# A change to a kernel

A Trainium2 kernel in Tile for eight cores. Each change is traced through the code before it is run; then its result is given, and at the end why.

## The inputs

From the reference program:

~~~python
kernel_name = 'mk_adaln_ffn_d1_seqx_r4_2a9412'
~~~

The reference program's inputs, by name, type and shape, before any split over the cores:

~~~text
x: bfloat16 [2, 1024, 256]
cond_512: bfloat16 [2, 128]
L0_cond_down_project: bfloat16 [256, 64]
L0_cond_down_gamma: bfloat16 [128, 64]
L0_cond_down_beta: bfloat16 [128, 64]
L0_cond_up_project: bfloat16 [64, 256]
L0_cond_up_gamma: bfloat16 [128, 256]
L0_cond_up_beta: bfloat16 [128, 256]
L0_ffn_w1: bfloat16 [1024, 256]
L0_ffn_b1: bfloat16 [1024]
L0_ffn_w2: bfloat16 [256, 1024]
L0_ffn_b2: bfloat16 [256]
~~~

## The kernel

This version passes the check below.

~~~python
from concourse import mybir
from concourse.libnrt import CoreAddress, get_dma_mask_from_physical, logical_to_physical_core_id
F32 = mybir.dt.float32
BF16 = mybir.dt.bfloat16
F16 = mybir.dt.float16
I16 = mybir.dt.int16
ALU = mybir.AluOpType
ACTF = mybir.ActivationFunctionType
AX = mybir.AxisListType
MAGIC = 1536.0
EPS = 1e-5
AFLOOR = 1e-5 * (1e-5 ** 0.5)
GROUPS = [[range(0, 3), range(3, 7), range(7, 8)], [range(0, 2), range(2, 5), range(5, 7), range(7, 8)]]
HALVES = (1, 2, 3, 4)
CORES = ("core_a", "core_b", "hbm")
def input_shard_spec():
    return {
        "x": ("core_a", ("core_b", "hbm"), None),
        "cond_512": ("core_a", None),
        "L0_ffn_w1": (CORES, None),
        "L0_ffn_w2": (None, CORES),
    }
def engines_to_rank0(base, rank):
    dst = logical_to_physical_core_id(base)
    src = logical_to_physical_core_id(base + rank)
    return CoreAddress.from_physical(dst), get_dma_mask_from_physical(src, dst)
def kernel(tc, ins, outs):
    nc = tc.nc
    out = outs[0]
    with (
        tc.sbuf_pool(name="const", bufs=1) as cp,
        tc.psum_pool(name="ptp", bufs=2) as ptp,
        tc.psum_pool(name="psm", bufs=2) as psm,
        tc.psum_pool(name="ph", bufs=4) as ph,
    ):
        def sb(shape, dt, name):
            return cp.tile(shape, dt, name=name)
        x_sb = sb([128, 2, 256], BF16, "x_sb")
        w1 = sb([128, 256], BF16, "w1")
        w2 = sb([128, 2, 128], BF16, "w2")
        cond = sb([128, 1], BF16, "cond")
        gd = sb([128, 2, 64], BF16, "gd")
        gu = sb([128, 2, 256], BF16, "gu")
        pd = sb([128, 2, 64], BF16, "pd")
        pu = sb([128, 256], BF16, "pu")
        b1 = sb([128, 1024], BF16, "b1")
        b2 = sb([128, 256], BF16, "b2")
        ident = sb([128, 128], BF16, "ident")
        ident16 = sb([128, 128], F16, "ident16")
        avg = sb([128, 128], F32, "avg")
        half = sb([128, 2], F32, "half")
        warm = sb([128, 256], BF16, "warm")
        tiny = sb([128, 2], F32, "tiny")
        condb = sb([128, 128], BF16, "condb")
        cond2 = sb([128, 192], BF16, "cond2")
        wd = sb([128, 2, 128], BF16, "wd")
        dbb = sb([128, 128], BF16, "dbb")
        wu = sb([128, 256], BF16, "wu")
        xT = sb([128, 2, 256], BF16, "xT")
        xs = sb([128, 256], BF16, "xs")
        act = sb([128, 256], BF16, "act")
        junk = sb([128, 256], BF16, "junk")
        part = sb([128, 2], F32, "part")
        parts = [sb([128, 8, 1], F32, f"parts{k}") for k in range(2)]
        mean = sb([128, 6], F32, "mean")
        wr = [sb([128, 256], BF16, f"wr{k}") for k in range(2)]
        wn = [sb([128, 256], BF16, f"wn{k}") for k in range(2)]
        wq = [sb([128, 256], BF16, f"wq{k}") for k in range(2)]
        w1T = sb([128, 8, 2, 128], BF16, "w1T")
        w2T = sb([128, 8, 256], BF16, "w2T")
        every = [[sb([128, len(ranks), 256], BF16, f"every{t}{ranks[0]}") for ranks in GROUPS[t]] for t in range(2)]
        st = [sb([128, 8], F32, f"st{t}") for t in range(2)]
        sg = [sb([128, 8], F32, f"sg{t}") for t in range(2)]
        q16 = [sb([128, 256], F16, f"q16{t}") for t in range(2)]
        qT = [sb([128, 256], BF16, f"qT{t}") for t in range(2)]
        dg = [sb([128, 128], BF16, f"dg{t}") for t in range(2)]
        g = [sb([128, 1026], F32, f"g{t}") for t in range(2)]
        jy = sb([128, 257], F32, "jy")
        jg = sb([128, 1025], F32, "jg")
        g16 = [sb([128, 1024], F16, f"g16{t}") for t in range(2)]
        gT = [sb([128, 1024], BF16, f"gT{t}") for t in range(2)]
        xb = [sb([128, 256], F32, f"xb{t}") for t in range(2)]
        outv = out[:, :, :].rearrange("b (r p t) d -> p (b r) t d", r=4, p=128, t=2)
        with (
            tc.collective(replica_groups=[list(range(8))], sems=12,
                          shared_outs=[parts[0][:], parts[1][:], w1T[:], w2T[:], *(e[:] for pair in every for e in pair)]) as cc,
            tc.manual_schedule(),
        ):
            nc.sync.dma_start(w1[:], ins["L0_ffn_w1"][:, :])
            nc.sync.dma_start(x_sb[:], ins["x"][0].rearrange("(p t) d -> p t d", t=2))
            nc.sync.dma_start(cond[:], ins["cond_512"].rearrange("o c -> c o"))
            nc.sync.dma_start(gd[:, 0, :], ins["L0_cond_down_gamma"][:, :])
            nc.sync.dma_start(pd[:], ins["L0_cond_down_project"].rearrange("(t p) h -> p t h", p=128))
            nc.sync.dma_start(gd[:, 1, :], ins["L0_cond_down_beta"][:, :])
            nc.sync.dma_start(gu[:, 0, :], ins["L0_cond_up_gamma"][:, :])
            nc.sync.dma_start(w2[:], ins["L0_ffn_w2"].rearrange("(t p) f -> p t f", p=128))
            nc.sync.dma_start(b1[:], ins["L0_ffn_b1"][:].unsqueeze(0).to_broadcast([128, 1024]))
            nc.vector.memset(tiny[:], 0.0)
            nc.vector.memset(ident[:], 1.0)
            nc.gpsimd.affine_select(
                out=ident[:], in_=ident[:], compare_op=ALU.is_equal, fill=0.0, base=0,
                pattern=[[-1, 128]], channel_multiplier=1,
            )
            nc.gpsimd.dma_start(gu[:, 1, :], ins["L0_cond_up_beta"][:, :])
            nc.gpsimd.dma_start(pu[0:64, :], ins["L0_cond_up_project"][:, :])
            nc.scalar.activation(tiny[:, 0:1], tiny[:, 1:2], ACTF.Gelu)
            nc.vector.memset(warm[:], 0.0)
            nc.vector.memset(cond2[:], 0.0)
            nc.vector.memset(pu[64:128, :], 1.0)
            nc.vector.memset(avg[:], 0.5 / 262144.0)
            nc.vector.memset(half[:, 0:1], 0.5)
            nc.vector.memset(half[:, 1:2], -0.5)
            for t in range(2):
                nc.vector.memset(g[t][:, 0:1], 32.0 * EPS ** 0.5)
                nc.vector.memset(g[t][:, 1025:1026], AFLOOR)
            pg_g, pg_b, pu_gb, pys = (ph.tile([128, 512], F32, tag="h", name=f"e{i}") for i in range(4))
            py = [psm.tile([128, 512], F32, tag="sm", name=f"py{t}") for t in range(2)]
            for t in range(2):
                nc.vector.memset(py[t][:, 0:1], 16.0 * EPS ** 0.5)
                nc.vector.memset(py[t][:, 257:258], AFLOOR)
            nc.vector.memset(pys[:, 0:1], 16.0 * EPS ** 0.5)
            fill = pg_b
            def filler(n, w=256):
                for _ in range(n):
                    nc.tensor.matmul(fill[:, 256:256 + w], warm[:, 0:128], warm[:, 0:w], start=True, stop=True)
            def sums_out(k):
                inc = cc.remote_dma_broadcast_einops(parts[k][:], part[:, k:k + 1], remote_sem=cc.sems[k], repeat="R p f -> S p R f")
                cc.wait_inc(cc.sems[k], inc, acquire=[parts[k][:]])
            filler(7)
            nc.scalar.activation(junk[:], w1[:], ACTF.Abs, accum_out=part[:, 0:1])
            sums_out(0)
            nc.gpsimd.dma_start(b2[:], ins["L0_ffn_b2"][:].unsqueeze(0).to_broadcast([128, 256]))
            nc.vector.tensor_copy(ident16[:], ident[:])
            ptw = ptp.tile([128, 1024], BF16, tag="tp", name="ptw")
            for c in range(2):
                nc.tensor.transpose(ptw[:, c * 128:(c + 1) * 128], w1[:, c * 128:(c + 1) * 128], ident[:])
            nc.scalar.copy(wr[0][:], ptw[:, 0:256])
            filler(1)
            ptx = ptp.tile([128, 1024], BF16, tag="tp", name="ptx")
            for t in range(2):
                for c in range(2):
                    nc.tensor.transpose(ptx[:, c * 256 + t * 128:c * 256 + t * 128 + 128],
                                        x_sb[:, t, c * 128:(c + 1) * 128], ident[:])
            nc.vector.tensor_copy(condb[:], cond[:].to_broadcast([128, 128]))
            nc.vector.tensor_reduce(mean[:, 0:1], parts[0][:].rearrange("p r o -> p (r o)"), AX.X, ALU.add)
            nc.scalar.copy(cond2[:, 64:128], cond[:].to_broadcast([128, 64]))
            nc.vector.tensor_copy(xT[:].rearrange("p c t -> p (c t)"), ptx[:, 0:512])
            nc.gpsimd.tensor_add(xs[:], xT[:, 0, :], xT[:, 1, :])
            nc.tensor.matmul(py[0][:, 1:257], ident[:], x_sb[:, 0, :], start=True, stop=False)
            nc.tensor.matmul(pg_g[:, 0:64], condb[:], gd[:, 0, :], start=True, stop=True)
            filler(1)
            for c in range(2):
                nc.vector.tensor_mul(wd[:, c, :].rearrange("p (k h) -> p k h", k=2), pd[:, c, :].unsqueeze(1).to_broadcast([128, 2, 64]),
                                     pg_g[:, 0:64].unsqueeze(1).to_broadcast([128, 2, 64]))
            pms = [None, None]
            def sums_in(k):
                pms[k] = ptp.tile([128, 512], F32, tag="tp", name="pm")
                if k:
                    nc.tensor.matmul(pms[k][:, 0:8], avg[:], parts[k][:].rearrange("p r o -> p (r o)"), start=True, stop=True)
                else:
                    nc.tensor.matmul(pms[k][:, 0:1], avg[:], mean[:, 0:1], start=True, stop=True)
            def thresh_sum(k):
                nc.vector.tensor_reduce(mean[:, k:k + 1], pms[k][:, 0:8], AX.X, ALU.add)
            def thresh(k):
                nc.vector.tensor_scalar(mean[:, 2 + k:3 + k], mean[:, 1:2] if k else pms[k][:, 0:1], 0.5 * EPS, None, op0=ALU.max)
            def ternary_a(k):
                nc.vector.tensor_scalar(wn[k][:], wr[k][:], -1.0, mean[:, 2 + k:3 + k], op0=ALU.mult, op1=ALU.is_gt)
            def ternary_b(k):
                nc.vector.scalar_tensor_tensor(wq[k][:], wr[k][:], mean[:, 2 + k:3 + k], wn[k][:], op0=ALU.is_gt, op1=ALU.subtract)
            sums_in(0)
            nc.tensor.matmul(pg_b[:, 0:64], condb[:], gd[:, 1, :], start=True, stop=True)
            nc.scalar.copy(dbb[:].rearrange("p (k h) -> p k h", k=2), pg_b[:, 0:64].unsqueeze(1).to_broadcast([128, 2, 64]))
            pdn = ptp.tile([128, 512], F32, tag="tp", name="pdn")[:, 0:256]
            nc.tensor.matmul(pdn, wd[:, 0, :], xT[:, 0, :], start=True, stop=False)
            nc.tensor.matmul(pu_gb[:, 0:256], cond2[:, 0:128], gu[:, 1, :], start=True, stop=False)
            nc.tensor.matmul(pu_gb[:, 0:256], cond2[:, 64:192], gu[:, 0, :], start=False, stop=True)
            nc.tensor.matmul(pdn, wd[:, 1, :], xT[:, 1, :], start=False, stop=False)
            nc.tensor.matmul(pdn, dbb[:], xs[:], start=False, stop=True)
            for t in range(2):
                nc.scalar.activation(act[:, t * 128:(t + 1) * 128], pdn[:, t * 128:(t + 1) * 128], ACTF.Relu)
            nc.tensor.matmul(pys[:, 1:257], ident[:], x_sb[:, 0, :], start=True, stop=False)
            nc.tensor.matmul(py[1][:, 1:257], ident[:], x_sb[:, 1, :], start=True, stop=False)
            thresh(0)
            ternary_a(0)
            ternary_b(0)
            nc.vector.tensor_mul(wu[:], pu[:], pu_gb[:, 0:256])
            nc.vector.reciprocal(mean[:, 4:5], mean[:, 2:3])
            nc.scalar.activation(junk[:], w2[:].rearrange("p t f -> p (t f)"), ACTF.Abs, accum_out=part[:, 1:2])
            inc = cc.remote_dma_broadcast_einops(w1T[:].rearrange("p r c f -> p r (c f)"), wq[0][:], remote_sem=cc.sems[2], repeat="R p f -> S p R f")
            cc.wait_inc(cc.sems[2], inc, acquire=[w1T[:]])
            sums_out(1)
            def y_mm(t, dst):
                nc.tensor.matmul(dst[:, 1:257], act[:, t * 128:(t + 1) * 128], wu[:], start=False, stop=True)
            def y_sq(t, src):
                nc.scalar.activation(jy[:], src[:, 0:257], ACTF.Square, scale=1.0 / 32.0, accum_out=st[t][:, 1:2])
            def y_quant(t):
                nc.vector.tensor_reduce(st[t][:, 0:1], py[t][:, 1:258], AX.X, ALU.max, apply_absolute_value=True)
                if t:
                    y_diag(0)
                nc.vector.tensor_scalar(st[t][:, 7:8], st[t][:, 0:1], 1.0 / 127.0, None, op0=ALU.mult)
                if t:
                    thresh_sum(1)
                nc.vector.reciprocal(st[t][:, 2:3], st[t][:, 7:8])
                if t:
                    thresh(1)
                if t:
                    nc.scalar.activation(q16[t][:], py[t][:, 1:257], ACTF.Copy, scale=st[t][:, 2:3], bias=MAGIC)
                else:
                    for s in (slice(0, 128), slice(128, 256)):
                        nc.vector.tensor_scalar(q16[t][:, s], py[t][:, 1 + s.start:1 + s.stop], st[t][:, 2:3], MAGIC, op0=ALU.mult, op1=ALU.add)
            def y_scale(t):
                nc.gpsimd.tensor_tensor(st[t][:, 4:5], st[t][:, 1:2], half[:, 0:1], ALU.pow)
                nc.gpsimd.tensor_scalar(st[t][:, 6:7], st[t][:, 2:3], st[t][:, 4:5], mean[:, 4:5], op0=ALU.mult, op1=ALU.mult)
            def y_trans(t):
                ptq = [ptp.tile([128, 1024], F16, tag="tp", name="ptq")]
                ptq.append(ptq[0] if t else ph.tile([128, 1024], F16, tag="h", name="ptqb"))
                for c in range(2):
                    nc.tensor.transpose(ptq[c][:, c * 128:(c + 1) * 128], q16[t][:, c * 128:(c + 1) * 128], ident16[:])
                if t == 0:
                    y_sq(1, py[1])
                    nc.scalar.copy(wr[1][:], ptw[:, 0:256])
                    for c in range(2):
                        s = slice(c * 128, (c + 1) * 128)
                        nc.scalar.activation(qT[t][:, s], ptq[c][:, s], ACTF.Copy, bias=-MAGIC)
                else:
                    nc.vector.tensor_scalar(qT[t][:], ptq[0][:, 0:256], MAGIC, None, op0=ALU.subtract)
            def y_diag(t):
                nc.vector.tensor_scalar(dg[t][:], ident[:], st[t][:, 6:7], None, op0=ALU.mult)
                nc.vector.reciprocal(st[t][:, 5:6], st[t][:, 6:7])
            y_mm(0, py[0])
            y_mm(0, pys)
            y_mm(1, py[1])
            ptw = ptp.tile([128, 1024], BF16, tag="tp", name="ptw")
            for c in range(2):
                nc.tensor.transpose(ptw[:, c * 128:(c + 1) * 128], w2[:, c, :], ident[:])
            y_sq(0, pys)
            y_quant(0)
            y_scale(0)
            filler(6)
            y_trans(0)
            sums_in(1)
            y_quant(1)
            ternary_a(1)
            ternary_b(1)
            y_scale(1)
            h = [[ph.tile([128, 512], F32, tag="h", name=f"h{t}{n}") for n in range(2)] for t in range(2)]
            def mm1(t, n, parts=(0, 1, 2)):
                s = h[t][n][:]
                for c in parts:
                    if c < 2:
                        nc.tensor.matmul(s, qT[t][:, c * 128:(c + 1) * 128], w1T[:, n * 4:(n + 1) * 4, c, :],
                                         start=(c == 0), stop=False)
                    else:
                        nc.tensor.matmul(s, dg[t][:], b1[:, n * 512:(n + 1) * 512], start=False, stop=True)
            mm1(0, 0)
            mm1(0, 1, (0,))
            y_trans(1)
            y_diag(1)
            mm1(0, 1, (1, 2))
            inc = cc.remote_dma_broadcast_einops(w2T[:], wq[1][:], remote_sem=cc.sems[3], repeat="R p f -> S p R f")
            cc.wait_inc(cc.sems[3], inc, acquire=[w2T[:]])
            for t in range(2):
                nc.gpsimd.tensor_tensor(xb[t][:], x_sb[:, t, :], b2[:], ALU.add)
            mm1(1, 0)
            mm1(1, 1)
            def gelu(t):
                for n in range(2):
                    nc.scalar.activation(g[t][:, 1 + n * 512:1 + (n + 1) * 512], h[t][n][:], ACTF.Gelu, scale=st[t][:, 5:6])
            def gmax(t, n):
                s = slice(1 + n * 512, n * 512 + 513 + n)
                nc.vector.tensor_reduce(sg[t][:, n:n + 1], g[t][:, s], AX.X, ALU.max, apply_absolute_value=True)
                if n == 1:
                    nc.vector.tensor_scalar(sg[t][:, 7:8], sg[t][:, 1:2], sg[t][:, 0:1], 1.0 / 127.0, op0=ALU.max, op1=ALU.mult)
                    nc.vector.reciprocal(sg[t][:, 2:3], sg[t][:, 7:8])
            def gsq(t, lo=0, hi=1025, col=3):
                nc.scalar.activation(jg[:, lo:hi], g[t][:, lo:hi], ACTF.Square, scale=1.0 / 64.0, accum_out=sg[t][:, col:col + 1])
            def grms(t):
                if t == 0:
                    nc.gpsimd.tensor_tensor(sg[t][:, 3:4], sg[t][:, 3:4], sg[t][:, 4:5], ALU.add)
                nc.gpsimd.tensor_tensor(sg[t][:, 5:6], sg[t][:, 3:4], half[:, 1:2], ALU.pow)
            def gscale(t):
                eng = nc.vector if t else nc.gpsimd
                eng.tensor_scalar(sg[t][:, 6:7], sg[t][:, 7:8], sg[t][:, 5:6], mean[:, 3:4], op0=ALU.mult, op1=ALU.mult)
            def gquant(t, n, eng, w=512):
                o, i = g16[t][:, n * w:(n + 1) * w], g[t][:, 1 + n * w:1 + (n + 1) * w]
                if eng is nc.scalar:
                    nc.scalar.activation(o, i, ACTF.Copy, scale=sg[t][:, 2:3], bias=MAGIC)
                else:
                    eng.tensor_scalar(o, i, sg[t][:, 2:3], MAGIC, op0=ALU.mult, op1=ALU.add)
            def gtrans(t, n, w=512):
                if w == 512:
                    pt = ptp.tile([128, 1024], F16, tag="tp", name="ptg")
                else:
                    pt = ph.tile([128, 1024], F16, tag="h", name="ptg")
                for c in range(0, w, 128):
                    nc.tensor.transpose(pt[:, c:c + 128], g16[t][:, n * w + c:n * w + c + 128], ident16[:])
                return pt
            def gevac(t, n, pt, eng, w=512):
                s = slice(n * w, (n + 1) * w)
                i = pt[:, n % 2 * w:(n % 2 + 1) * w] if t == 0 else pt[:, 0:w]
                if eng is nc.scalar:
                    nc.scalar.activation(gT[t][:, s], i, ACTF.Copy, bias=-MAGIC)
                else:
                    nc.vector.tensor_scalar(gT[t][:, s], i, MAGIC, None, op0=ALU.subtract)
            def mm2(t, pos, order):
                for i, (k, c) in enumerate(order):
                    cols, po = pos[k]
                    nc.tensor.matmul(po[:, cols], gT[t][:, c * 128:(c + 1) * 128], w2T[:, c, cols],
                                     start=all(q != k for q, _ in order[:i]), stop=all(q != k for q, _ in order[i + 1:]))
            def combine(t, pos):
                for cols, po in pos:
                    own = every[t][0][:, 0, cols]
                    nc.vector.scalar_tensor_tensor(own, po[:, cols], sg[t][:, 6:7], xb[t][:, cols], op0=ALU.mult, op1=ALU.add)
            def send(t, pos):
                engines = [mybir.EngineType.Pool] + ([mybir.EngineType.SP] if t else [])
                for arm in tc.SwitchCoreId(engines, n=128):
                    rank = arm.logical % 8
                    base = arm.logical - rank
                    pieces = [cols for cols, _ in pos] if rank in HALVES else [slice(0, 256)]
                    for k, ranks in enumerate(GROUPS[t]):
                        if rank and rank in ranks:
                            dst, mask = engines_to_rank0(base, rank)
                            for cols in pieces:
                                cc.remote_dma(every[t][k][:, ranks.index(rank), cols], every[t][0][:, 0, cols], remote_sem=cc.sems[5 + 3 * t + k],
                                              pid=dst.pnc, routing_id=dst.rid, dma_engine_mask=mask, local_sem=cc.sems[4])
                    if t and rank:
                        cc.wait_inc(cc.sems[4], (1 + len(pieces)) * mask.bit_count(), acquire_for_writing=[e[0][:, 0, :] for e in every], block_collective=True)
                    elif t:
                        for u in range(2):
                            for k, ranks in enumerate(GROUPS[u]):
                                total = sum((2 if u and j in HALVES else 1) * engines_to_rank0(base, j)[1].bit_count() for j in ranks if j)
                                cc.wait_inc(cc.sems[5 + 3 * u + k], total, acquire=[every[u][k][:]])
                                nc.sync.dma_start(outv[:, ranks.start:ranks[-1] + 1:ranks.step, u, :], every[u][k][:])
            gelu(0)
            gmax(0, 0)
            gmax(0, 1)
            gsq(0, 0, 513, 3)
            gelu(1)
            gsq(0, 513, 1025, 4)
            gquant(0, 0, nc.vector)
            gquant(0, 1, nc.gpsimd)
            nc.gpsimd.tensor_tensor(mean[:, 5:6], parts[0][:, 0, :], parts[1][:, 0, :], ALU.add)
            nc.gpsimd.tensor_tensor(junk[:, 0:1], w1T[:, 0, 0, 0:1], w2T[:, 0, 0:1], ALU.add)
            grms(0)
            gscale(0)
            t0a = gtrans(0, 0)
            t0b = gtrans(0, 1)
            gmax(1, 0)
            for n in range(4):
                gevac(0, n, (t0a, t0b)[n // 2], nc.scalar, 256)
            gmax(1, 1)
            po0 = [(slice(0, 256), psm.tile([128, 512], F32, tag="sm", name="po"))]
            mm2(0, po0, [(0, c) for c in range(8)])
            gsq(1)
            chunks = (0, 2, 1, 3)
            gquant(1, 0, nc.vector, 256)
            nc.vector.tensor_copy(sg[0][:, 1:2], sg[0][:, 6:7])
            gquant(1, 2, nc.gpsimd, 256)
            gquant(1, 1, nc.vector, 256)
            gquant(1, 3, nc.gpsimd, 256)
            combine(0, po0)
            t1 = {n: gtrans(1, n, 256) for n in chunks}
            grms(1)
            send(0, po0)
            for n, eng in zip(chunks, (nc.scalar, nc.scalar, nc.vector, nc.vector)):
                gevac(1, n, t1[n], eng, 256)
            gscale(1)
            po1 = [(slice(0, 128), psm.tile([128, 512], F32, tag="sm", name="po")),
                   (slice(128, 256), ph.tile([128, 512], F32, tag="h", name="po"))]
            mm2(1, po1, [(k, c) for k in range(2) for c in range(8)])
            combine(1, po1)
            send(1, po1)
~~~

## The check

Each version is built for the chip and then run in the instruction-level simulator with its race detector on. The run must end, and the outputs must be finite and agree with the reference within bounds. A version can fail by a data race, a semaphore race, a deadlock, NaN or inf, wrong values, a read of memory that it has not written, or a refusal by the build. The simulator fills memory that was never written with NaN and refuses most reads of bytes that still belong to an earlier tile. Tile gives a tile its slot at its first write; tiles of one tag take their slots in the order in which the code first writes them, while other ready work may be reordered; a deadlock over slots is found when the kernel is built.

## Change 1, to the kernel above

~~~diff
--- before.py
+++ after.py
@@ -82,7 +82,7 @@
         xb = [sb([128, 256], F32, f"xb{t}") for t in range(2)]
         outv = out[:, :, :].rearrange("b (r p t) d -> p (b r) t d", r=4, p=128, t=2)
         with (
-            tc.collective(replica_groups=[list(range(8))], sems=12,
+            tc.collective(replica_groups=[list(range(8))], sems=11,
                           shared_outs=[parts[0][:], parts[1][:], w1T[:], w2T[:], *(e[:] for pair in every for e in pair)]) as cc,
             tc.manual_schedule(),
         ):
@@ -321,15 +321,15 @@
                         if rank and rank in ranks:
                             dst, mask = engines_to_rank0(base, rank)
                             for cols in pieces:
-                                cc.remote_dma(every[t][k][:, ranks.index(rank), cols], every[t][0][:, 0, cols], remote_sem=cc.sems[5 + 3 * t + k],
-                                              pid=dst.pnc, routing_id=dst.rid, dma_engine_mask=mask, local_sem=cc.sems[4])
+                                cc.remote_dma(every[t][k][:, ranks.index(rank), cols], every[t][0][:, 0, cols], remote_sem=cc.sems[4 + 3 * t + k],
+                                              pid=dst.pnc, routing_id=dst.rid, dma_engine_mask=mask, local_sem=cc.sems[0])
                     if t and rank:
-                        cc.wait_inc(cc.sems[4], (1 + len(pieces)) * mask.bit_count(), acquire_for_writing=[e[0][:, 0, :] for e in every], block_collective=True)
+                        cc.wait_inc(cc.sems[0], (1 + len(pieces)) * mask.bit_count(), acquire_for_writing=[e[0][:, 0, :] for e in every], block_collective=True)
                     elif t:
                         for u in range(2):
                             for k, ranks in enumerate(GROUPS[u]):
                                 total = sum((2 if u and j in HALVES else 1) * engines_to_rank0(base, j)[1].bit_count() for j in ranks if j)
-                                cc.wait_inc(cc.sems[5 + 3 * u + k], total, acquire=[every[u][k][:]])
+                                cc.wait_inc(cc.sems[4 + 3 * u + k], total, acquire=[every[u][k][:]])
                                 nc.sync.dma_start(outv[:, ranks.start:ranks[-1] + 1:ranks.step, u, :], every[u][k][:])
             gelu(0)
             gmax(0, 0)
~~~

### Trace

1. Hunk by hunk.
   - Hunk 1: `sems=12` becomes `sems=11`. `shared_outs` is unchanged.
   - Hunk 2, sends: `remote_sem` moves from `5 + 3 * t + k` to `4 + 3 * t + k`, and `local_sem` from `cc.sems[4]` to `cc.sems[0]`.
   - Hunk 2, sender's wait: `cc.sems[4]` becomes `cc.sems[0]`, same count.
   - Hunk 2, rank 0's wait: `5 + 3 * u + k` becomes `4 + 3 * u + k`.
   - No buffer, bank, tag, shape or slice changes.

2. Do the indices stay in range and distinct? `GROUPS[0]` has three entries, so t=0 gives 4, 5, 6. `GROUPS[1]` has four, so t=1 gives 7, 8, 9, 10. The earlier phases use 0 and 1 (`sums_out(k)`), 2 (w1T) and 3 (w2T). The top index is 10 and 11 semaphores exist. Sender and receiver use the same formula, with t in one and u in the other, so t=1, k=3 is sent on 10 and waited on 10. Only index 0 has two uses.

3. Did anything else use index 4? `cc.sems[4]` appeared only as the local semaphore and its wait, and both have moved. Index 4 now counts group `range(0, 3)` at t=0: ranks 1 and 2 increment it on rank 0, and rank 0 waits for the sum of their mask bit counts. No leftover local increment lands there.

4. Index 0, first use. `sums_out(0)` broadcasts `part[:, 0:1]` to every core with `remote_sem=cc.sems[0]`, then `cc.wait_inc(cc.sems[0], inc, acquire=[parts[0][:]])`. On every core this waits for the increments that the broadcast returned as `inc`. Second use: each nonzero rank's own sends increment its own semaphore 0. Can one of these meet the first wait in place of a late peer's broadcast?

5. Trace from the first wait to the first send on rank 3. `nc.vector.tensor_reduce(mean[:, 0:1], parts[0][:]...)` needs the acquired `parts[0]`. From it follow `sums_in(0)`, `thresh(0)`, `ternary_a(0)`, `ternary_b(0)`, the w1T exchange, `mm1`, `gelu`, `mm2`, and `combine(0, po0)`, which writes `every[0][0][:, 0, cols]`. The send reads those bytes. The first local increment therefore comes after the complete first wait by data dependence, with all peers' broadcast increments already in.

6. Is the issuing engine ordered too? The t=0 arms run on Pool. Before them Pool has `nc.gpsimd.tensor_tensor(mean[:, 5:6], parts[0][:, 0, :], parts[1][:, 0, :], ALU.add)`, a read of the acquired `parts[0]`, and the send also waits for combine. No later instruction reads `parts[0]`, so no consumer takes a fresh wait on the old value after local increments start.

7. Can a foreign increment meet the second wait instead? That wait asks for `(1 + len(pieces)) * mask.bit_count()`. For rank 3, in `HALVES`, pieces is 2 at t=1: two transfers there, plus two at t=0 if `HALVES` applies there as well.

8. The t=0 count needs care: `pieces = [cols for cols, _ in pos]` with `po0` holding one entry gives 1 at t=0. So rank 3 makes 1+2 transfers and rank 6 makes 1+1, matching the formula. All broadcast increments on semaphore 0 were consumed by the first wait, so only the core's own sends remain.

9. Does the wait count from the first one's value? Semaphore 0 is already at `inc`. An absolute wait would pass at once; a relative one would need `inc` plus the send count. The name `wait_inc`, fed with a broadcast's returned `inc` and here with a count of increments, reads as relative. Its body is not printed, nor is any rule tying a semaphore to one kind of use. This is the residual risk.

10. Rank 0 makes no send and its arm has no second `cc.wait_inc` on `cc.sems[0]`, so it likely does not hang there. No other core's t=0 or t=1 send increments semaphore 0 on rank 0, because `local_sem` counts at the sender. The Trainium skill's caution that two DMAs in flight sharing a semaphore can fill each other's count does not bite between broadcast and sends, as step 5 separates them. Among the sends, the wait takes the full total.

11. Weighing: indices fit, totals agree, and no memory access moves. The riskiest point is semaphore 0 shared between broadcast arrivals and local completions. It is closed by the `tensor_reduce` on `parts[0]` and the Pool read of it ahead of the sends. The forecast is a pass, with a semaphore race as the alternative if the reuse is counted differently.

Verdict before the run: it passes the check (chance of passing: 80 in 100).

### Result

The version passed the check.

## Why change 1 passed

A near version failed with a semaphore race:

~~~text
concourse.bass_interp.WorkerRaceCondition: Worker process crashed during simulation: 1 (exit code 1)
Worker 1 raised bass_rust.SemaphoreRace: core 4 (I-402) increments semaphore 103:collective_2_88 from 16 to 24 and is ordered neither after PE (I-3316)'s wait for it >= 16 nor after core 0 (I-263) (incremented it to 2), core 7 (I-263) (incremented it to 4), core 1 (I-263) (incremented it to 6), core 6 (I-263) (incremented it to 8), core 3 (I-263) (incremented it to 10), core 2 (I-263) (incremented it to 12), core 5 (I-263) (incremented it to 14), core 4 (I-263) (incremented it to 16), which that wait counted: on hardware it may land first and be what that wait saw instead.
~~~

From that version to this one:

~~~diff
--- before.py
+++ after.py
@@ -83,5 +83,5 @@
         outv = out[:, :, :].rearrange("b (r p t) d -> p (b r) t d", r=4, p=128, t=2)
         with (
-            tc.collective(replica_groups=[list(range(8))], sems=8,
+            tc.collective(replica_groups=[list(range(8))], sems=11,
                           shared_outs=[parts[0][:], parts[1][:], w1T[:], w2T[:], *(e[:] for pair in every for e in pair)]) as cc,
             tc.manual_schedule(),
@@ -322,5 +322,5 @@
                             dst, mask = engines_to_rank0(base, rank)
                             for cols in pieces:
-                                cc.remote_dma(every[t][k][:, ranks.index(rank), cols], every[t][0][:, 0, cols], remote_sem=cc.sems[1 + 3 * t + k],
+                                cc.remote_dma(every[t][k][:, ranks.index(rank), cols], every[t][0][:, 0, cols], remote_sem=cc.sems[4 + 3 * t + k],
                                               pid=dst.pnc, routing_id=dst.rid, dma_engine_mask=mask, local_sem=cc.sems[0])
                     if t and rank:
@@ -330,5 +330,5 @@
                             for k, ranks in enumerate(GROUPS[u]):
                                 total = sum((2 if u and j in HALVES else 1) * engines_to_rank0(base, j)[1].bit_count() for j in ranks if j)
-                                cc.wait_inc(cc.sems[1 + 3 * u + k], total, acquire=[every[u][k][:]])
+                                cc.wait_inc(cc.sems[4 + 3 * u + k], total, acquire=[every[u][k][:]])
                                 nc.sync.dma_start(outv[:, ranks.start:ranks[-1] + 1:ranks.step, u, :], every[u][k][:])
             gelu(0)
~~~

The change holds because the ranks' arrivals on rank 0 still use semaphores, one for each group and t, that no broadcast uses. `remote_sem=cc.sems[4 + 3 * t + k]` uses 4 to 6 at t=0 and 7 to 10 at t=1, while the broadcasts use 0 to 3.

The near version wrote `1 + 3 * t + k`. Rank 4 is in `range(3, 7)`, so k=1 at t=0 and it lands on `cc.sems[2]`, the w1T semaphore. That matches the message: core 4 (I-402) raises a semaphore from 16 to 24, while PE (I-3316) waits for 16, made of eight broadcast increments of 2. The only other broadcast semaphore that rank 4's sends raise is its own `cc.sems[0]`, and no PE instruction reads `parts[0]`. Rank 4 reaches its send after w1T arrived at rank 4; nothing tells it that rank 0's copy has landed or that rank 0's PE has waited. The rule, stated by the message, is that such an increment may land first and be counted in place of a broadcast.

The reused `cc.sems[0]` differs. Its second increments are a core's own local completions, and that core's send reads what `combine` wrote, which follows `nc.vector.tensor_reduce(mean[:, 0:1], parts[0][:]...)`. That read of the `acquire=` buffer waits for the full broadcast count on the same core. A pass in the simulator settles nothing about the chip.

The trace in hindsight. The forecast was right. Step 5 decided it, with step 2 for the arrivals' fresh indices.

Step 4, "On every core this waits", is false: this `cc.wait_inc` only declares the count, and the later readers of `parts[0]` wait, as step 5 goes on to use.

Step 9, "An absolute wait would pass at once", is too strong for rank 4, if its mask has the 8 bits suggested by 16 to 24: (1 + 2) * 8 is 24, above the broadcast's 16, though the t=0 send's 8 alone would make up the difference. The step rested on the unprinted body of `wait_inc`; the count is in fact relative, since `cc.wait_inc` declares what the semaphore will gain, on top of what was declared before. Step 7's conditional t=0 count was corrected by step 8: one piece, then two.

To carry over. When a change reuses a collective semaphore, check for each later increment that it is ordered after the earlier wait on the core that owns the semaphore, or after the increments which that wait counted: a core's own local completions can be ordered by its data chain, while a peer's arrival needs an order reaching back from the receiver's wait or from the increments which it counted.
